# A change to a kernel

A Trainium2 kernel in raw Bass. Each change is traced through the code before it is run; then its result is given, and at the end why.

## The inputs

From the reference program:

~~~python
kernel_name = 'mk_conv_attn_hybrid_d2_conv_nchw128_a9adb0'
~~~

The reference program's inputs, by name, type and shape:

~~~text
x: float32 [2, 128, 48, 48]
L0_conv_Wx: float32 [128, 128]
L0_conv_bx: float32 [128]
L0_conv_Wp: float32 [128, 128]
L0_conv_bp: float32 [128]
L0_conv_f_conv_w: float32 [64, 4]
L0_conv_f_conv_b: float32 [64]
L0_conv_f_Wd: float32 [64, 64]
L0_conv_f_bd: float32 [64]
L0_conv_f_WB: float32 [64, 64]
L0_conv_f_WC: float32 [64, 64]
L0_conv_f_Alog: float32 [64, 64]
L0_conv_f_D: float32 [64]
L0_conv_r_conv_w: float32 [64, 4]
L0_conv_r_conv_b: float32 [64]
L0_conv_r_Wd: float32 [64, 64]
L0_conv_r_bd: float32 [64]
L0_conv_r_WB: float32 [64, 64]
L0_conv_r_WC: float32 [64, 64]
L0_conv_r_Alog: float32 [64, 64]
L0_conv_r_D: float32 [64]
L1_attn_w_qkv: float32 [128, 3072]
L1_attn_w_out: float32 [1024, 128]
L1_attn_b_out: float32 [128]
L1_ffn_router_w: float32 [128, 8]
L1_ffn_router_b: float32 [8]
L1_ffn_expert_w: float32 [8, 128, 128]
L1_ffn_expert_b: float32 [8, 128]
~~~

## The kernel

This version passes the check below. Parts that the changes do not touch are left out, as marked.

~~~python
from contextlib import ExitStack
import concourse.bass as bass
from concourse import mybir
ALU = mybir.AluOpType
ACT = mybir.ActivationFunctionType
AX = mybir.AxisListType
F32 = mybir.dt.float32
F16 = mybir.dt.float16
BF16 = mybir.dt.bfloat16
ds = bass.ds
P = 128
NB = 2
L = 48 * 48
NT = L // P
TT = NB * NT
W = 384
NC = L // W
D2 = P // 2
NS = 64
TAPS = 4
NG = 4
GS = NS // NG
NPAIR = NS // 2
H = 8
E = 8
SCALE = float(P) ** -0.5
BANK = 512
class Mem:
    def __init__(self, nc, ctx):
        self.nc, self.ctx = nc, ctx
    def sb(self, name, shape, dt=F32):
        return self.ctx.enter_context(self.nc.sbuf_tensor(name, shape, dt))
    def ps(self, name, shape, dt=F32):
        return self.ctx.enter_context(self.nc.psum_tensor(name, shape, dt))
    def sem(self, name):
        return self.ctx.enter_context(self.nc.semaphore(name))
def load_phase(nc, m, dram, sbuf):
    loaded = m.sem("loaded")
    n = len(sbuf)
    with nc.Block() as block:
        @block.sync
        def _(sp):
            for name in sbuf:
                sp.dma_start(sbuf[name][:], dram[name]).then_inc(loaded, 16)
            sp.wait_ge(loaded, 16 * n)
def stem_phase(nc, m, s):
    xin, u, xt, delta, dx = s["xin"], s["u"], s["xt"], s["delta"], s["dx"]
    par, ident = s["par"], s["ident"]
    bx, cb, bd, dd = (par[:, k:k + 1] for k in (0, 1, 2, 3))
    taps = [par[:, 4 + k:5 + k] for k in range(TAPS)]
    xg = delta
    stats = m.sb("gn_stats", [P, NB, NC, 6])
    mv = m.sb("gn_mv", [P, NB, 2])
    moments = m.sb("gn_moments", [P, NB, 2])
    group = m.sb("gn_group", [P, NB, 2])
    gvar = m.sb("gn_var", [P, NB])
    rstd = m.sb("gn_rstd", [P, NB])
    eps = m.sb("gn_eps", [P, 1])
    gps = m.ps("gn_ps", [P, BANK])
    proj = m.ps("proj_ps", [P, 4, BANK])
    dve = m.sem("stem_dve")
    stats_in = m.sem("moments_ready")
    group_ps = m.sem("group_ready")
    var_in = m.sem("gvar_ready")
    std_in = m.sem("gstd_ready")
    xg_in = m.sem("xg_ready")
    u_ps = m.sem("u_ps_ready")
    u_in = m.sem("u_ready")
    v_in = m.sem("conv_ready")
# ... lines 70 to 76 left out
    const_in = m.sem("stem_const")
    with nc.Block() as block:
        @block.vector
        def _(v):
            count = 0
            def link(ins):
                nonlocal count
                count += 1
                ins.then_inc(dve, 1)
                v.wait_ge(dve, count)
            nc.vector.memset(eps[:], 1e-5).then_inc(const_in, 1)
            nc.vector.memset(u[:, :, 0:TAPS - 1], 0.0)
            nc.vector.memset(s["state"][:], 0.0)
            for b in range(NB):
                for c in range(NC):
                    last = nc.vector.bn_stats(stats[:, b, c, :], xin[:, b, c * W:(c + 1) * W])
            link(last)
            for b in range(NB):
                last = nc.vector.bn_aggr(mv[:, b, :], stats[:, b, :, :])
            link(last)
            nc.vector.tensor_copy(moments[:, :, 0], mv[:, :, 0])
            link(nc.vector.tensor_tensor(moments[:, :, 1], mv[:, :, 0], mv[:, :, 0], ALU.mult))
            nc.vector.tensor_tensor(moments[:, :, 1], moments[:, :, 1], mv[:, :, 1],
                                    ALU.add).then_inc(stats_in, 1)
            v.wait_ge(group_ps, 1)
            link(nc.vector.tensor_copy(group[:], gps[:, 0:2 * NB].rearrange("p (b k) -> p b k", b=NB)))
            link(nc.vector.tensor_tensor(gvar[:], group[:, :, 0], group[:, :, 0], ALU.mult))
            nc.vector.tensor_tensor(gvar[:], group[:, :, 1], gvar[:], ALU.subtract).then_inc(var_in, 1)
            v.wait_ge(std_in, 1)
            link(nc.vector.reciprocal(rstd[:], gvar[:]))
            for b in range(NB):
                nc.vector.tensor_scalar(xg[:, b, :], xin[:, b, :], group[:, b, 0:1], rstd[:, b:b + 1],
                                        ALU.subtract, ALU.mult).then_inc(xg_in, 1)
            for b in range(NB):
                v.wait_ge(u_in, 2 * NC * (b + 1))
                link(nc.vector.tensor_scalar(xt[:, b, :], u[:, b, 0:L], taps[0], cb, ALU.mult, ALU.add))
                for k in range(1, TAPS):
                    ins = nc.vector.scalar_tensor_tensor(out=xt[:, b, :], in0=u[:, b, k:k + L], scalar=taps[k],
                                                         in1=xt[:, b, :], op0=ALU.mult, op1=ALU.add)
                    if k < TAPS - 1:
                        link(ins)
                ins.then_inc(v_in, 1)
            for b in range(NB):
                v.wait_ge(z_exp, b + 1)
                scr = s["scratch"][:, b, :]
                link(nc.vector.tensor_scalar(scr, dx[:, b, :], 1.0, None, ALU.add))
                nc.vector.scalar_tensor_tensor(out=dx[:, b, :], in0=scr, scalar=1.0, in1=dx[:, b, :],
                                               op0=ALU.subtract, op1=ALU.subtract).then_inc(u1_in, 1)
                v.wait_ge(u1_in, b + 1)
                link(nc.vector.tensor_tensor(delta[:, b, :], delta[:, b, :], dx[:, b, :], ALU.subtract))
                v.wait_ge(ln_in, b + 1)
                link(nc.vector.tensor_tensor(delta[:, b, :], delta[:, b, :], scr, ALU.add))
                link(nc.vector.tensor_tensor(dx[:, b, :], delta[:, b, :], xt[:, b, :], ALU.mult))
        @block.tensor
        def _(pe):
            pe.wait_ge(stats_in, 1)
            nc.tensor.matmul(gps[:, 0:2 * NB], s["gavg"][:], moments[:].rearrange("p b k -> p (b k)"),
                             start=True, stop=True).then_inc(group_ps, 1)
            for b in range(NB):
                pe.wait_ge(xg_in, b + 1)
                for c in range(NC):
                    k = b * NC + c
                    if k >= 4:
                        pe.wait_ge(u_in, 2 * (k - 3))
                    nc.tensor.matmul(proj[:, k % 4, 0:W], s["wxT"][:], xg[:, b, c * W:(c + 1) * W],
                                     start=True, stop=True).then_inc(u_ps, 1)
            for b in range(NB):
                pe.wait_ge(xt_in, b + 1)
                for c in range(NC):
                    k = b * NC + c
                    if k < 4:
                        pe.wait_ge(u_in, 2 * NB * NC)
                    else:
                        pe.wait_ge(z_used, k - 3)
                    nc.tensor.matmul(proj[:, k % 4, 0:W], s["wd"][:], xt[:, b, c * W:(c + 1) * W],
                                     start=True, stop=True).then_inc(z_ps, 1)
        @block.scalar
        def _(act):
            act.wait_ge(const_in, 1)
            act.wait_ge(var_in, 1)
            nc.scalar.activation(gvar[:], gvar[:], ACT.Sqrt, bias=eps[:]).then_inc(std_in, 1)
            for b in range(NB):
                for c in range(NC):
                    k = b * NC + c
                    act.wait_ge(u_ps, k + 1)
                    lo = TAPS - 1 + c * W
                    nc.scalar.activation(u[0:D2, b, lo:lo + W], proj[0:D2, k % 4, 0:W], ACT.Identity,
                                         bias=bx[0:D2]).then_inc(u_in, 1)
                    hi = TAPS - 1 + L - 1 - c * W
                    nc.scalar.activation(u[D2:P, b, hi - W + 1:hi + 1][:, ::-1], proj[D2:P, k % 4, 0:W],
                                         ACT.Identity, bias=bx[D2:P]).then_inc(u_in, 1)
            for b in range(NB):
                act.wait_ge(v_in, b + 1)
                nc.scalar.activation(xt[:, b, :], xt[:, b, :], ACT.Silu).then_inc(xt_in, 1)
            for b in range(NB):
                act.wait_ge(xt_in, b + 1)
                for c in range(NC):
                    k = b * NC + c
                    act.wait_ge(z_ps, k + 1)
                    cols = slice(c * W, (c + 1) * W)
                    nc.scalar.activation(dx[:, b, cols], proj[:, k % 4, 0:W], ACT.Abs,
                                         bias=bd).then_inc(z_abs, 1)
                    nc.scalar.activation(delta[:, b, cols], proj[:, k % 4, 0:W], ACT.Relu,
                                         bias=bd).then_inc(z_used, 1)
                act.wait_ge(z_abs, NC * (b + 1))
                nc.scalar.activation(dx[:, b, :], dx[:, b, :], ACT.Exp, scale=-1.0).then_inc(z_exp, 1)
            for b in range(NB):
                act.wait_ge(u1_in, b + 1)
                nc.scalar.activation(s["scratch"][:, b, :], s["scratch"][:, b, :], ACT.Ln).then_inc(ln_in, 1)
            nc.scalar.activation(s["alog"][:], s["alog"][:], ACT.Exp).then_inc(const_in, 1)
            act.wait_ge(const_in, 2)
            nc.scalar.mul(s["aneg"][:], s["alog"][:], -1.0)
        @block.gpsimd
        def _(pool):
            nc.gpsimd.tensor_scalar(s["dd"][:], ident[:], dd, None, ALU.mult)
            nc.gpsimd.tensor_copy(s["sel"][:], s["sel32"][:])
def split_phase(nc, m, s, b):
    xt, parts = s["xt"], s["parts"]
    ps = m.ps(f"bc_ps{b}", [P, 4, 2, BANK])
    rest = m.sb(f"bc_rest{b}", [P, 4, 2, W])
    ps_ready = m.sem(f"bc_ps_ready{b}")
    first = m.sem(f"first_part{b}")
    rest_in = m.sem(f"rest_ready{b}")
    second = m.sem(f"second_part{b}")
    third = m.sem(f"third_part{b}")
    jobs = [(g, c) for g in range(2 * NG) for c in range(0, NC, 2)]
    def out(g, c, rows):
        return parts[rows, g, c * W:(c + 2) * W].rearrange("p (j w) -> p j w", j=2)
    with nc.Block() as block:
        @block.tensor
        def _(pe):
            for k, (g, c) in enumerate(jobs):
                if k >= 4:
                    pe.wait_ge(rest_in, k - 3)
                for j in range(2):
                    mm = nc.tensor.matmul(ps[:, k % 4, j, 0:W], s["bcw"][:, g, :],
                                          xt[:, b, (c + j) * W:(c + j + 1) * W], start=True, stop=True)
                mm.then_inc(ps_ready, 1)
        @block.scalar
        def _(act):
            for k, (g, c) in enumerate(jobs):
                act.wait_ge(ps_ready, k + 1)
                nc.scalar.copy(out(g, c, slice(0, P)), ps[:, k % 4, :, 0:W]).then_inc(first, 1)
                if k >= 1:
                    g1, c1 = jobs[k - 1]
                    act.wait_ge(rest_in, k)
                    nc.scalar.copy(out(g1, c1, slice(D2, P)), rest[D2:P, (k - 1) % 4]).then_inc(second, 1)
            act.wait_ge(rest_in, len(jobs))
            nc.scalar.copy(out(*jobs[-1], slice(D2, P)), rest[D2:P, (len(jobs) - 1) % 4]).then_inc(second, 1)
        @block.vector
        def _(v):
            for k, (g, c) in enumerate(jobs):
                v.wait_ge(first, k + 1)
                if k >= 4:
                    v.wait_ge(third, k - 3)
                nc.vector.tensor_tensor(rest[D2:P, k % 4], ps[D2:P, k % 4, :, 0:W], out(g, c, slice(D2, P)),
                                        ALU.subtract).then_inc(rest_in, 1)
        @block.gpsimd
        def _(pool):
            rows = slice(96, P)
            for k, (g, c) in enumerate(jobs):
                pool.wait_ge(second, k + 1)
                nc.gpsimd.tensor_tensor(out(g, c, rows), rest[rows, k % 4], out(g, c, rows),
                                        ALU.subtract).then_inc(third, 1)
def scan_phase(nc, m, s, b):
    xt, delta, dx, u = s["xt"], s["delta"], s["dx"], s["u"]
    parts, sel, aneg, state = s["parts"], s["sel"], s["aneg"], s["state"]
    bps = m.ps(f"b_ps{b}", [P, 2, BANK])
    cps = m.ps(f"c_ps{b}", [P, 2, BANK])
    da = m.ps(f"da_ps{b}", [P, 2, BANK])
    yps = m.ps(f"y_ps{b}", [P, BANK])
    dbx = m.sb(f"dbx{b}", [P, 2, 2, W])
    hh = m.sb(f"h{b}", [P, 2, 2, W])
    csb = m.sb(f"c_sb{b}", [P, 2, 2, W])
    prod = m.sb(f"ch{b}", [P, 2, 2, W])
    names = ("b_ready", "c_ready", "c_copied", "da_ready", "dbx_ready", "scanned", "prod_ready",
             "state_saved", "summed", "y_taken")
    (b_ready, c_ready, c_copied, da_ready, dbx_ready, scanned, prod_ready,
     state_saved, summed, y_taken) = (m.sem(f"{n}{b}") for n in names)
    last_pair = NC * NPAIR - 1
    def pairs(engine, step):
        for c in range(NC):
            head = 1 if c else 3
            for q in range(head):
                step(c, q, q % 2, c * NPAIR + q)
            with engine.Fori(head // 2, NPAIR // 2 - 2) as k:
                q = 2 * k + 1
                step(c, q, 1, c * NPAIR + q)
                step(c, q + 1, 0, c * NPAIR + q + 1)
            for q in range(NPAIR - 3, NPAIR):
                step(c, q, q % 2, c * NPAIR + q)
    with nc.Block() as block:
        @block.tensor
        def _(pe):
            def broadcast(c, q, n, base, ps, used, ready):
                if not (isinstance(n, int) and n < 1):
                    pe.wait_ge(used, n)
                if isinstance(q, int):
                    c, q = (c + 1, q - NPAIR) if q >= NPAIR else (c, q)
                    g, i = q // (GS // 2), q % (GS // 2)
                    rhs = parts[:, base + g, c * W:(c + 1) * W]
                    lhs = [sel[:, (2 * i + j) * P:(2 * i + j + 1) * P] for j in range(2)]
                else:
                    g, i = q // (GS // 2), q % (GS // 2)
                    flat = parts[:].rearrange("p g l -> p (g l)")
                    rhs = flat[:, ds(g * L + (base * L + c * W), W)]
                    lhs = [sel[:, ds(i * (2 * P) + j * P, P)] for j in range(2)]
                for j in range(2):
                    mm = nc.tensor.matmul(ps[:, j, 0:W], lhs[j], rhs, start=True, stop=True)
                mm.then_inc(ready, 1)
            def broadcast_b(c, q, n):
                if not (isinstance(n, int) and n > last_pair):
                    broadcast(c, q, n, 0, bps, dbx_ready, b_ready)
            def broadcast_c(c, q, n):
                if not (isinstance(n, int) and n > last_pair):
                    broadcast(c, q, n, NG, cps, c_copied, c_ready)
            def add(par, n, closes=False):
                pe.wait_ge(prod_ready, n + 1)
                for j in range(2):
                    mm = nc.tensor.matmul(yps[:, 0:W], s["ident"][:], prod[:, par, j, :],
                                          start=False, stop=closes and j == 1)
                mm.then_inc(summed, 1)
            def step(c, q, par, n):
                first = isinstance(q, int) and q == 0
                broadcast_c(c, q + 1, n + 1)
                broadcast_b(c, q + 2, n + 2)
                if first:
                    if c >= 1:
                        add(1 - par, n - 1, closes=True)
                        pe.wait_ge(y_taken, 2 * c)
                    nc.tensor.matmul(yps[:, 0:W], s["dd"][:], xt[:, b, c * W:(c + 1) * W],
                                     start=True, stop=False)
                else:
                    add(1 - par, n - 1)
            broadcast_b(0, 0, 0)
            broadcast_c(0, 0, 0)
            broadcast_b(0, 1, 1)
            pairs(pe, step)
            add(1, last_pair, closes=True)
        @block.scalar
        def _(act):
            def take_y(c):
                act.wait_ge(summed, (c + 1) * NPAIR)
                lo, hi = TAPS - 1 + c * W, TAPS - 1 + L - 1 - c * W
                nc.scalar.copy(u[0:D2, b, lo:lo + W], yps[0:D2, 0:W]).then_inc(y_taken, 1)
                nc.scalar.copy(u[D2:P, b, hi - W + 1:hi + 1][:, ::-1], yps[D2:P, 0:W]).then_inc(y_taken, 1)
            def step(c, q, par, n):
                early = isinstance(n, int) and n < 1
                for j in range(2):
                    if not early:
                        act.wait_ge(scanned, 2 * n - 1 + j)
                    nc.scalar.activation(da[:, j, 0:W], delta[:, b, c * W:(c + 1) * W], ACT.Exp,
                                         scale=aneg[:, 2 * q + j:2 * q + j + 1] if isinstance(q, int)
                                         else aneg[:, ds(2 * q + j, 1)]).then_inc(da_ready, 1)
                act.wait_ge(c_ready, n + 1)
                if not (isinstance(n, int) and n < 2):
                    act.wait_ge(prod_ready, n - 1)
                nc.scalar.copy(csb[:, par], cps[:, :, 0:W]).then_inc(c_copied, 1)
                if c >= 1 and isinstance(q, int) and q == 0:
                    take_y(c - 1)
            pairs(act, step)
            take_y(NC - 1)
        @block.vector
        def _(v):
            def times_b(c, par, n):
                v.wait_ge(b_ready, n + 1)
                dxc = dx[:, b, c * W:(c + 1) * W].rearrange("p (o w) -> p o w", o=1).broadcast_to([P, 2, W])
                nc.vector.tensor_tensor(dbx[:, par], bps[:, :, 0:W], dxc, ALU.mult).then_inc(dbx_ready, 1)
            def step(c, q, par, n):
                if not (isinstance(n, int) and n < 2):
                    v.wait_ge(state_saved, n - 1)
                v.wait_ge(dbx_ready, n + 1)
                for j in range(2):
                    v.wait_ge(da_ready, 2 * n + 1 + j)
                    initial = state[:, 2 * q + j:2 * q + j + 1] if isinstance(q, int) else \
                        state[:, ds(2 * q + j, 1)]
                    nc.vector.tensor_tensor_scan(hh[:, par, j, :], da[:, j, 0:W], dbx[:, par, j, :],
                                                 initial if c else 0.0, ALU.mult,
                                                 ALU.add).then_inc(scanned, 1)
                    if j == 0 and not (isinstance(n, int) and n == last_pair):
                        if not (isinstance(n, int) and n < 1):
                            v.wait_ge(scanned, 2 * n)
                        times_b(c + (isinstance(q, int) and q == NPAIR - 1), 1 - par, n + 1)
            times_b(0, 0, 0)
            pairs(v, step)
        @block.gpsimd
        def _(pool):
            def step(c, q, par, n):
                pool.wait_ge(scanned, 2 * n + 2)
                pool.wait_ge(c_copied, n + 1)
                if not (isinstance(n, int) and n < 2):
                    pool.wait_ge(summed, n - 1)
                nc.gpsimd.tensor_tensor(prod[:, par], hh[:, par], csb[:, par], ALU.mult).then_inc(prod_ready, 1)
                keep = state[:, 2 * q:2 * q + 2] if isinstance(q, int) else state[:, ds(2 * q, 2)]
                nc.gpsimd.tensor_copy(keep, hh[:, par, :, W - 1]).then_inc(state_saved, 1)
            pairs(pool, step)
def token_phase(nc, m, s):
    t, u, xin, ident = s["t"], s["u"], s["xin"], s["ident"]
    tok_hi, tok_lo, xT_hi, xT_lo = s["tok_hi"], s["tok_lo"], s["xT_hi"], s["xT_lo"]
    tps = m.ps("t_ps", [P, 2, 4, P])
    xps = m.ps("xh_ps", [P, 2, 4, P])
    stats = m.sb("ln1_stats", [P, TT, 6])
    mv = m.sb("ln1_mv", [P, TT, 2])
    std = m.sb("ln1_std", [P, TT])
    rstd = m.sb("ln1_rstd", [P, TT])
    eps = m.sb("ln1_eps", [P, 1])
    xh = m.sb("xh", [P, TT, P])
    t_ps = m.sem("t_ps_ready")
    t_in = m.sem("t_ready")
    st = m.sem("ln1_stats_ready")
    mv_in = m.sem("ln1_mv_ready")
    std_in = m.sem("ln1_std_ready")
    rstd_in = m.sem("ln1_rstd_ready")
    xh_in = m.sem("xh_ready")
    ones_in = m.sem("xh_ones")
    hi_in = m.sem("tok_hi_ready")
    x_ps = m.sem("xT_ps_ready")
    xhi = m.sem("xT_hi_ready")
    xlo = m.sem("xT_lo_ready")
    NQ = TT // 4
    with nc.Block() as block:
        @block.tensor
        def _(pe):
            for k in range(NQ):
                if k >= 2:
                    pe.wait_ge(t_in, k - 1)
                for r in range(4):
                    b, i = divmod(4 * k + r, NT)
                    lo = TAPS - 1 + i * P
                    nc.tensor.matmul(tps[:, k % 2, r, :], u[:, b, lo:lo + P], s["wpT"][:],
                                     start=True, stop=False)
                    mm = nc.tensor.matmul(tps[:, k % 2, r, :], xin[:, b, i * P:(i + 1) * P], ident[:],
                                          start=False, stop=True)
                mm.then_inc(t_ps, 1)
            pe.wait_ge(ones_in, 1)
            for k in range(NQ):
                if k >= 2:
                    pe.wait_ge(xlo, k - 1)
                for r in range(4):
                    mm = nc.tensor.transpose(xps[:, k % 2, r, :], xh[:, 4 * k + r, :], ident[:])
                mm.then_inc(x_ps, 1)
        @block.vector
        def _(v):
            nc.vector.memset(eps[:], 1e-5)
            for k in range(NQ):
                v.wait_ge(t_ps, k + 1)
                bp = s["rows"][:, 0:P].rearrange("p (o c) -> p o c", o=1).broadcast_to([P, 4, P])
                nc.vector.tensor_tensor(t[:, 4 * k:4 * k + 4, :], tps[:, k % 2], bp, ALU.add).then_inc(t_in, 1)
            v.wait_ge(t_in, NQ)
            for k in range(TT):
                last = nc.vector.bn_stats(stats[:, k, :], t[:, k, :])
            last.then_inc(st, 1)
            v.wait_ge(st, 1)
            for k in range(TT):
                last = nc.vector.bn_aggr(mv[:, k, :], stats[:, k, :])
            last.then_inc(mv_in, 1)
            v.wait_ge(std_in, 1)
            nc.vector.reciprocal(rstd[:], std[:]).then_inc(rstd_in, 1)
            v.wait_ge(rstd_in, 1)
            for k in range(TT):
                last = nc.vector.tensor_scalar(xh[:, k, :], t[:, k, :], mv[:, k, 0:1], rstd[:, k:k + 1],
                                               ALU.subtract, ALU.mult)
            last.then_inc(xh_in, 1)
            v.wait_ge(xh_in, 1)
            nc.vector.memset(xh[:, :, 0], 1.0).then_inc(ones_in, 1)
            bo = s["rows"][:, P:2 * P].rearrange("p (o c) -> p o c", o=1).broadcast_to([P, TT, P])
            nc.vector.tensor_tensor(t[:], t[:], bo, ALU.add)
            for k in range(NQ):
                v.wait_ge(xhi, k + 1)
                cols = slice(4 * k * P, (4 * k + 4) * P)
                nc.vector.tensor_tensor(xT_lo[:, cols], xps[:, k % 2].rearrange("p r t -> p (r t)"),
                                        xT_hi[:, cols], ALU.subtract).then_inc(xlo, 1)
        @block.scalar
        def _(act):
            act.wait_ge(mv_in, 1)
            nc.scalar.activation(std[:], mv[:, :, 1], ACT.Sqrt, bias=eps[:]).then_inc(std_in, 1)
            for k in range(NQ):
                act.wait_ge(x_ps, k + 1)
                nc.scalar.copy(xT_hi[:, 4 * k * P:(4 * k + 4) * P],
                               xps[:, k % 2].rearrange("p r t -> p (r t)")).then_inc(xhi, 1)
        @block.gpsimd
        def _(pool):
            pool.wait_ge(ones_in, 1)
            nc.gpsimd.tensor_copy(tok_hi[:], xh[:]).then_inc(hi_in, 1)
            pool.wait_ge(hi_in, 1)
            nc.gpsimd.tensor_tensor(tok_lo[:], xh[:], tok_hi[:], ALU.subtract)
def weight_phase(nc, m, s):
    wqkvT, wo = s["wqkvT"], s["wo"]
# ... lines 465 to 476 left out
    all_in = m.sem("m_allbig_ready")
    with nc.Block() as block:
        @block.vector
        def _(v):
            count = 0
            def link(ins):
                nonlocal count
                count += 1
                ins.then_inc(step_in, 1)
                v.wait_ge(step_in, count)
            for k in range(3):
                for h in range(H):
                    last = nc.vector.tensor_scalar(dT[:, k, h, :], wqkvT[:, k, h, :], wqkvT[:, k, h, 0:1],
                                                   None, ALU.subtract)
            last.then_inc(d_in, 1)
            nc.vector.memset(vo[:], 0.0)
            v.wait_ge(w_ps, 1)
            qk = wps[:, 0:2].rearrange("p a r e -> p (a r) e")
            nc.vector.tensor_reduce(ext[:, 0, :], qk, AX.X, ALU.max)
            link(nc.vector.tensor_reduce(ext[:, 1, :], qk, AX.X, ALU.min))
            nc.vector.scalar_tensor_tensor(out=big[:], in0=ext[:, 1, :], scalar=-1.0, in1=ext[:, 0, :],
                                           op0=ALU.mult, op1=ALU.max).then_inc(big_in, 1)
            v.wait_ge(all_in, 1)
            link(nc.vector.tensor_scalar(allbig[:], allbig[:], 1e-30, None, ALU.max))
            link(nc.vector.reciprocal(inv[:], allbig[:]))
            nc.vector.tensor_scalar(escale[:], allbig[:], SCALE, None, ALU.mult)
            for h in range(H):
                last = nc.vector.tensor_scalar(mn[:, h, :], wps[:, h // 4, h % 4, :], inv[:, h:h + 1], None,
                                               ALU.mult)
            link(last)
            link(nc.vector.tensor_copy(m_hi[:], mn[:].rearrange("p h e -> p (h e)")))
            nc.vector.tensor_tensor(m_lo[:], mn[:].rearrange("p h e -> p (h e)"), m_hi[:], ALU.subtract)
            v.wait_ge(w_ps, 2)
            nc.vector.tensor_copy(vo[:, :, 0:P], wps[:, 2:4].rearrange("p a r e -> p (a r) e"))
            nc.vector.memset(vo[0:1, :, P:P + 1], 1.0)
            nc.vector.tensor_copy(s["ident16"][:], s["ident"][:])
        @block.tensor
        def _(pe):
            pe.wait_ge(d_in, 1)
            for h in range(H):
                mm = nc.tensor.matmul(wps[:, h // 4, h % 4, :], dT[:, 0, h, :], dT[:, 1, h, :],
                                      start=True, stop=True)
            mm.then_inc(w_ps, 1)
            for h in range(H):
                mm = nc.tensor.matmul(wps[:, 2 + h // 4, h % 4, :], dT[:, 2, h, :], wo[:, h, :],
                                      start=True, stop=True)
            mm.then_inc(w_ps, 1)
        @block.gpsimd
        def _(pool):
            pool.wait_ge(big_in, 1)
            nc.gpsimd.partition_all_reduce(allbig[:], big[:], P, bass.bass_isa.ReduceOp.max).then_inc(all_in, 1)
def attention_phase(nc, m, s):
    t, xT_hi, xT_lo, tok_hi, tok_lo = s["t"], s["xT_hi"], s["xT_lo"], s["tok_hi"], s["tok_lo"]
    m_hi, m_lo, vo, escale, ident16 = s["m_hi"], s["m_lo"], s["vo"], s["escale"], s["ident16"]
    NF = NB * H * NC
    KP = NT // 2
    RING = 3 * NC
    TC = W // P
# ... lines 535 to 549 left out
    OW = P + 1
# ... lines 551 to 573 left out
    def image(F):
        return F // (H * NC)
    def at(F):
        return (F % RING) * W
    def tile(F):
        return image(F) * NT + (F % NC) * TC
    def head(F):
        return (F // NC) % H
    LEAD = 2 * NC
    MLEAD = NC
    def schedule(engine, body):
        def turn(G, half, proj=True, mx=True, row=True, main=True, prev=True):
            body(G, half, proj, mx, row, main, prev)
        for G in range(2):
            turn(G, G, mx=False, row=False, main=False, prev=False)
        with engine.Fori(1, MLEAD // 2) as k:
            G = 2 * k
# ... lines 591 to 594 left out
        with engine.Fori((MLEAD + 2) // 2, LEAD // 2) as k:
            G = 2 * k
# ... lines 597 to 600 left out
        with engine.Fori((LEAD + 2) // 2, NF // 2) as k:
            G = 2 * k
            turn(G, 0)
            turn(G + 1, 1)
        with engine.Fori(NF // 2, (NF + MLEAD) // 2) as k:
            G = 2 * k
# ... lines 607 to 610 left out
        with engine.Fori((NF + MLEAD + 2) // 2, (NF + LEAD) // 2) as k:
            G = 2 * k
            turn(G, 0, proj=False, mx=False, row=False)
            turn(G + 1, 1, proj=False, mx=False, row=False)
    def wait(engine, sem, value):
        if not isinstance(value, int) or value > 0:
            engine.wait_ge(sem, value)
    with nc.Block() as block:
        @block.tensor
        def _(pe):
            def misc_free(G, user, proj, row, prev):
                if user == "out" and row:
                    pe.wait_ge(row_in, G - MLEAD)
                elif user != "proj" and proj:
                    pe.wait_ge(qh_in, G + 1)
                    pe.wait_ge(ql_in, G + 1)
                elif prev:
                    wait(pe, o_in, G - LEAD - 1)
                    if isinstance(G, int) and G == LEAD + 1:
                        pe.wait_ge(row_in, G - MLEAD - 1)
                elif row:
                    pe.wait_ge(row_in, G - MLEAD - 1)
                    pe.wait_ge(ql_in, G)
                elif not (isinstance(G, int) and G == 0):
                    pe.wait_ge(qh_in, G)
                    pe.wait_ge(ql_in, G)
            def project(G):
                cols = ds(image(G) * L + (G % NC) * W, W)
                w = ds(head(G) * P, P)
                nc.tensor.matmul(misc[:, 0:W], m_hi[:, w], xT_hi[:, cols], start=True, stop=False)
                nc.tensor.matmul(misc[:, 0:W], m_hi[:, w], xT_lo[:, cols], start=False, stop=False)
                nc.tensor.matmul(misc[:, 0:W], m_lo[:, w], xT_hi[:, cols], start=False,
                                 stop=True).then_inc(q_ps, 1)
            def weighted_sum(kp, F, n):
                if kp == 0:
# ... lines 646 to 648 left out
                for j in range(2):
# ... lines 650 to 653 left out
                    mm = nc.tensor.matmul(pvps[:, 0:W], tok_lo[:, keys], hi, start=False,
                                          stop=kp == KP - 1 and j == 1)
                mm.then_inc(pv_done, 1)
            def output(F, par):
                pe.wait_ge(z_in, F + 1)
                w = ds(head(F) * OW, OW)
                for i in range(TC):
                    mm = nc.tensor.matmul(out_ps[:, i, :], z[:, par, i * P:(i + 1) * P], vo_flat[:, w],
                                          start=True, stop=True)
                mm.then_inc(o_ps, 1)
            def body(G, half, proj, mx, row, main, prev):
                F, M, R = G - LEAD, G - MLEAD, G - MLEAD - 1
                for kp in range(KP):
                    n, nm = F * KP + kp, M * KP + kp
                    if kp == 0 and proj:
                        misc_free(G, "proj", proj, row, prev)
                        project(G)
                    if kp == 3 and row:
                        misc_free(G, "row", proj, row, prev)
                        pe.wait_ge(mneg_in, R + 1)
                        for i in range(TC):
                            mm = nc.tensor.matmul(misc[0:1, i * P:(i + 1) * P], mneg[:, 1 - half, i:i + 1],
                                                  ident16[:], start=True, stop=True)
                        mm.then_inc(row_ps, 1)
                    if kp == 5 and prev:
                        misc_free(G, "out", proj, row, prev)
                        output(F - 1, 1 - half)
                    if main:
# ... lines 682 to 687 left out
                        for j in range(2):
                            keys = ds(k0 + (2 * kp + j) * P, P)
                            o = sps[:, sb, j, 0:W]
                            nc.tensor.matmul(o, xT_hi[:, keys], q_hi[:, q], start=True, stop=False)
                            nc.tensor.matmul(o, xT_hi[:, keys], q_lo[:, q], start=False, stop=False)
                            mm = nc.tensor.matmul(o, xT_lo[:, keys], q_hi[:, q], start=False, stop=True)
                        mm.then_inc(s_ready, 1)
                    if mx:
# ... lines 696 to 699 left out
                        for j in range(2):
                            keys = ds(image(M) * L + (2 * (kp % 3) + j) * W, W)
                            mm = nc.tensor.matmul(mps[:, j, 0:W], q_hi[:, q], xT_hi[:, keys],
                                                  start=True, stop=True)
                        mm.then_inc(mx_ps, 1)
                    if kp >= 2 and main:
                        weighted_sum(kp - 2, F, n - 2)
                    elif kp < 2 and prev:
                        weighted_sum(kp + KP - 2, F - 1, n - 2)
            schedule(pe, body)
# ... lines 710 to 714 left out
        def _(act):
            def take_z(F, par):
                act.wait_ge(pv_done, (F + 1) * KP)
                wait(act, o_ps, F)
                nc.scalar.copy(z[:, par, :], pvps[:, 0:W]).then_inc(z_in, 1)
            def body(G, half, proj, mx, row, main, prev):
                F, R = G - LEAD, G - MLEAD - 1
                if main:
                    nc.scalar.copy(scale[:, half:half + 1], escale[:, ds(head(F), 1)]).then_inc(scale_in, 1)
                    act.wait_ge(scale_in, F + 1)
                for kp in range(KP):
                    if kp == 0 and proj:
                        act.wait_ge(q_ps, G + 1)
                        nc.scalar.copy(q_hi[:, ds(at(G), W)], misc[:, 0:W]).then_inc(qh_in, 1)
                    if kp == 2 and prev:
                        take_z(F - 1, 1 - half)
                    if kp == 3 and row:
                        act.wait_ge(row_ps, R + 1)
                        nc.scalar.copy(q_hi[0:1, ds(at(R), W)], misc[0:1, 0:W]).then_inc(row_in, 1)
                    if main:
                        n = F * KP + kp
                        src = sps[:, (half + kp) % 2, :, 0:W]
                        sc = scale[:, half:half + 1]
                        act.wait_ge(s_ready, n + 1)
                        wait(act, pv_done, n - 2)
                        nc.scalar.activation(p_hi[:, kp % 3], src, ACT.Exp, scale=sc).then_inc(exp_hi, 1)
                        wait(act, lo_in, n - 2)
                        nc.scalar.activation(p32[:, kp % 3], src, ACT.Exp, scale=sc).then_inc(exp_in, 1)
            schedule(act, body)
            take_z(NF - 1, 1)
        @block.vector
        def _(v):
            def add_output(F, par):
                v.wait_ge(o_ps, F + 1)
                nc.vector.reciprocal(rl[:, par, :], out_ps[:, :, P]).then_inc(rl_in, 1)
                v.wait_ge(rl_in, F + 1)
                for i in range(TC):
                    tok = t_flat[:, ds((tile(F) + i) * P, P)]
                    ins = nc.vector.scalar_tensor_tensor(out=tok, in0=out_ps[:, i, 0:P],
                                                         scalar=rl[:, par, i:i + 1], in1=tok,
                                                         op0=ALU.mult, op1=ALU.add)
                ins.then_inc(o_in, 1)
            def body(G, half, proj, mx, row, main, prev):
                F, M, R = G - LEAD, G - MLEAD, G - MLEAD - 1
                if row:
                    v.wait_ge(mx_part, (R + 1) * KP)
                    nc.vector.tensor_reduce(mx_sb[:, 1 - half, :], mxp[:, 1 - half], AX.X,
                                            ALU.max).then_inc(mx_in, 1)
                    v.wait_ge(mx_in, R + 1)
                    nc.vector.tensor_scalar(mneg[:, 1 - half, :], mx_sb[:, 1 - half, :], -1.0, None,
                                            ALU.mult).then_inc(mneg_in, 1)
                for kp in range(KP):
                    n, nm = F * KP + kp, M * KP + kp
                    if mx:
                        v.wait_ge(mx_ps, nm + 1)
                        nc.vector.tensor_reduce(mxp[:, half, kp // 3, kp % 3:kp % 3 + 1], mps[:, :, 0:W],
                                                AX.XY, ALU.max).then_inc(mx_part, 1)
                    if kp == 0 and proj:
                        v.wait_ge(qh_in, G + 1)
                        cols = ds(at(G), W)
                        nc.vector.tensor_tensor(q_lo[:, cols], misc[:, 0:W], q_hi[:, cols],
                                                ALU.subtract).then_inc(ql_in, 1)
                    if kp == 5 and prev:
                        add_output(F - 1, 1 - half)
                    if main:
                        v.wait_ge(exp_in, n + 1)
                        wait(v, pv_done, n - 2)
                        nc.vector.tensor_tensor(p_lo[:, kp % 3], p32[:, kp % 3], p_hi[:, kp % 3],
                                                ALU.subtract).then_inc(lo_in, 1)
            schedule(v, body)
            add_output(NF - 1, 1)
def expert_phase(nc, m, s, out):
# ... lines 787 to 795 left out
    before = m.sb("before", [P, E, E])
# ... lines 797 to 821 left out
    NQ = TT // 4
    with nc.Block() as block:
        @block.vector
        def _(v):
            count = 0
            def link(ins):
                nonlocal count
                count += 1
                ins.then_inc(dve, 1)
                v.wait_ge(dve, count)
            nc.vector.memset(eps[:], 1e-5)
            link(nc.vector.memset(before[:], 0.0))
            for e in range(1, E):
                nc.vector.memset(before[:, e, 0:e], 1.0)
            for k in range(TT):
                last = nc.vector.bn_stats(stats[:, k, :], t[:, k, :])
            link(last)
            for k in range(TT):
                last = nc.vector.bn_aggr(mv[:, k, :], stats[:, k, :])
            last.then_inc(mv_in, 1)
            v.wait_ge(std_in, 1)
            link(nc.vector.reciprocal(rstd[:], std[:]))
            for k in range(TT):
                ins = nc.vector.tensor_scalar(x2[:, k, :], t[:, k, :], mv[:, k, 0:1], rstd[:, k:k + 1],
                                              ALU.subtract, ALU.mult)
                if k % 4 == 3:
                    ins.then_inc(x2_in, 1)
            v.wait_ge(r_ps, 1)
            rb = s["rows"][:, 2 * P:2 * P + E].rearrange("p (o c) -> p o c", o=1).broadcast_to([P, TT, E])
            link(nc.vector.tensor_tensor(lg[:], rps[:, 0:TT * E].rearrange("p (t e) -> p t e", t=TT), rb,
                                         ALU.add))
            link(nc.vector.tensor_reduce(top[:], lg[:], AX.X, ALU.max))
            full = [P, TT, E, E]
            topb = top[:].rearrange("p (t o) -> p t o", o=1).broadcast_to([P, TT, E])
            nc.vector.tensor_tensor(ex[:], lg[:], topb, ALU.subtract).then_inc(sub_in, 1)
            mine = lg[:].rearrange("p t (e o) -> p t e o", o=1).broadcast_to(full)
            other = lg[:].rearrange("p t (o j) -> p t o j", o=1).broadcast_to(full)
            pre = before[:].rearrange("p (o e) j -> p o e j", o=1).broadcast_to(full)
            nc.vector.tensor_tensor(gt[:], other, mine, ALU.is_gt)
            link(nc.vector.tensor_tensor(eq[:], other, mine, ALU.is_equal))
            link(nc.vector.tensor_tensor(eq[:], eq[:], pre, ALU.mult))
            link(nc.vector.tensor_tensor(gt[:], gt[:], eq[:], ALU.add))
            link(nc.vector.tensor_reduce(rank[:], gt[:], AX.X, ALU.add))
            v.wait_ge(ex_in, 1)
            link(nc.vector.scalar_tensor_tensor(out=ex[:], in0=rank[:], scalar=2.0, in1=ex[:],
                                                op0=ALU.is_lt, op1=ALU.mult))
            link(nc.vector.tensor_reduce(den[:], ex[:], AX.X, ALU.add))
            link(nc.vector.reciprocal(den[:], den[:]))
            denb = den[:].rearrange("p (t o) -> p t o", o=1).broadcast_to([P, TT, E])
            nc.vector.tensor_tensor(wgt[:], ex[:], denb, ALU.mult).then_inc(w_in, 1)
            v.wait_ge(w_in, 1)
            for k in range(0, TT, 2):
                for e in range(E):
                    if e % 4 == 0:
                        v.wait_ge(e_ps, k + 1 + e // 4)
                    for r in range(2):
                        if e:
                            v.wait_ge(e_used, k * E + 2 * e + r - 1)
                        nc.vector.scalar_tensor_tensor(
                            out=t[:, k + r, :], in0=eps_ps[:, r, e // 4, (e % 4) * P:(e % 4 + 1) * P],
                            scalar=wgt[:, k + r, e:e + 1], in1=t[:, k + r, :], op0=ALU.mult,
                            op1=ALU.add).then_inc(e_used, 1)
        @block.tensor
        def _(pe):
            for k in range(NQ):
                pe.wait_ge(x2_in, k + 1)
                if k >= 2:
                    pe.wait_ge(a_used, k - 1)
                for r in range(4):
                    mm = nc.tensor.transpose(aps[:, k % 2, r * P:(r + 1) * P], x2[:, 4 * k + r, :], ident[:])
                mm.then_inc(a_ps, 1)
            pe.wait_ge(a_used, NQ)
            for k in range(TT):
                mm = nc.tensor.matmul(rps[:, k * E:(k + 1) * E], x2T[:, k, :], s["rw"][:], start=True,
                                      stop=True)
            mm.then_inc(r_ps, 1)
            def experts(k):
                for j in range(2):
                    if k >= 2:
                        pe.wait_ge(e_used, (k - 2) * E + (j + 1) * E)
                    for r in range(2):
                        mm = nc.tensor.matmul(eps_ps[:, r, j, :], x2T[:, k + r, :],
                                              s["ew"][:, 4 * j:4 * j + 4, :].rearrange("p e c -> p (e c)"),
                                              start=True, stop=True)
                    mm.then_inc(e_ps, 1)
            def result(k):
                pe.wait_ge(a_used, NQ + NQ + k - 1 if k >= 1 else 2 * NQ)
                pe.wait_ge(e_used, (4 * k + 4) * E)
                for r in range(4):
                    i = 4 * k + r
                    o = aps[:, k % 2, r * P:(r + 1) * P]
                    nc.tensor.matmul(o, t[:, i, :], ident[:], start=True, stop=False)
                    mm = nc.tensor.matmul(o, s["eb"][:], wT[:, i * P:(i + 1) * P], start=False, stop=True)
                mm.then_inc(a_ps, 1)
            experts(0)
            pe.wait_ge(w_in, 1)
            for k in range(NQ):
                pe.wait_ge(a_used, NQ + k - 1)
                for r in range(4):
                    mm = nc.tensor.transpose(aps[0:E, k % 2, r * P:(r + 1) * P], wgt[:, 4 * k + r, :],
                                             ident[:])
                mm.then_inc(a_ps, 1)
            for k in range(2, TT, 2):
                experts(k)
                if k % 4 == 0:
                    result(k // 4 - 1)
            result(NQ - 1)
        @block.scalar
        def _(act):
            act.wait_ge(mv_in, 1)
            nc.scalar.activation(std[:], mv[:, :, 1], ACT.Sqrt, bias=eps[:]).then_inc(std_in, 1)
            for k in range(NQ):
                act.wait_ge(a_ps, k + 1)
                nc.scalar.copy(x2T[:, 4 * k:4 * k + 4, :].rearrange("p r t -> p (r t)"),
                               aps[:, k % 2, :]).then_inc(a_used, 1)
            act.wait_ge(sub_in, 1)
            nc.scalar.activation(ex[:], ex[:], ACT.Exp).then_inc(ex_in, 1)
            for k in range(NQ):
                act.wait_ge(a_ps, NQ + k + 1)
                nc.scalar.copy(wT[:, 4 * k * P:(4 * k + 4) * P], aps[0:E, k % 2, :]).then_inc(a_used, 1)
            for k in range(NQ):
                act.wait_ge(a_ps, 2 * NQ + k + 1)
                if k >= 2:
                    act.wait_ge(stored[k % 2], 16 * SPL[k - 2])
                nc.scalar.copy(ob[:, k % 2, :], aps[:, k % 2, :]).then_inc(a_used, 1)
        @block.sync
        def _(sp):
            for k in range(NQ):
                sp.wait_ge(a_used, 2 * NQ + k + 1)
                for b, lo, hi in SPANS[k]:
                    off = lo - 4 * k * P
                    sp.dma_start(out[b, :, lo - b * L:hi - b * L],
                                 ob[:, k % 2, off:off + hi - lo]).then_inc(stored[k % 2], 16)
            for k in (NQ - 2, NQ - 1):
                sp.wait_ge(stored[k % 2], 16 * SPL[k])
def spans(k):
    lo, hi = 4 * k * P, (4 * k + 4) * P
    return [(b, max(lo, b * L), min(hi, (b + 1) * L)) for b in range(NB)
            if max(lo, b * L) < min(hi, (b + 1) * L)]
SPANS = [spans(k) for k in range(TT // 4)]
SPL = [sum(len(x) for x in SPANS[k % 2:k + 1:2]) for k in range(TT // 4)]
def hybrid_kernel(nc, dram, out):
    with ExitStack() as ctx:
        m = Mem(nc, ctx)
        s = {"ident": m.sb("ident", [P, P]), "t": None}
# ... lines 967 to 970 left out
        s["wpT"] = m.sb("wpT", [P, P])
        with ExitStack() as outer:
            mo = Mem(nc, outer)
            s["xin"] = mo.sb("xin", [P, NB, L])
            s["u"] = mo.sb("u", [P, NB, L + TAPS - 1])
            with ExitStack() as inner:
                mi = Mem(nc, inner)
                for name, shape in (("par", [P, 8]), ("alog", [P, NS]), ("aneg", [P, NS]), ("wxT", [P, P]),
# ... lines 979 to 982 left out
                for name in ("xt", "delta", "dx"):
                    s[name] = mi.sb(name, [P, NB, L])
                with ExitStack() as part:
                    mp = Mem(nc, part)
                    s["scratch"] = mp.sb("scratch", [P, NB, L])
                    s["sel32"] = mp.sb("sel32", [P, GS * P])
                    first = ("xin", "gavg", "wxT", "par", "ident", "wd", "alog", "sel32", "bcw", "wpT", "rows",
                             "rw", "ew", "eb")
                    load_phase(nc, mp, dram, {k: s[k] for k in first})
                    stem_phase(nc, mp, s)
                with ExitStack() as part:
                    s["parts"] = Mem(nc, part).sb("parts", [P, 2 * NG, L], BF16)
                    for b in range(NB):
                        with ExitStack() as one:
                            split_phase(nc, Mem(nc, one), s, b)
                        with ExitStack() as one:
                            scan_phase(nc, Mem(nc, one), s, b)
            raise_t = Mem(nc, outer)
            token_out(nc, raise_t, s, dram, out)
def token_out(nc, mo, s, dram, out):
# ... lines 1003 to 1005 left out
    for name in ("xT_hi", "xT_lo"):
        s[name] = mo.sb(name, [P, TT * P], F16)
    with ExitStack() as part:
        token_phase(nc, Mem(nc, part), s)
    with ExitStack() as heads:
# ... lines 1011 to 1031 left out
    par = np.zeros((P, 8), f32)
# ... lines 1033 to 1064 left out
def kernel(**inputs):
    import numpy as np
    from concourse import bacc
    from concourse.bass_utils import run_bass_kernel_spmd
    nc = bacc.Bacc("TRN2", target_bir_lowering=False, num_devices=1)
    arrays = {f"in_{k}": np.ascontiguousarray(v) for k, v in _layout(inputs).items()}
    dram = {k[3:]: nc.dram_tensor(k, a.shape, mybir.dt.from_np(a.dtype), kind="ExternalInput").ap()
            for k, a in arrays.items()}
    out = nc.dram_tensor("out", (NB, P, L), F32, kind="ExternalOutput").ap()
    hybrid_kernel(nc, dram, out)
    r = run_bass_kernel_spmd(nc, [arrays], core_ids=[0])
    return r.results[0]["out"].reshape(NB, P, 48, 48)
~~~

## The check

Each version is built for the chip and then run in the instruction-level simulator with its race detector on. The run must end, and the outputs must be finite and agree with the reference within bounds. A version can fail by a data race, a semaphore race, a deadlock, NaN or inf, wrong values, a read of memory that it has not written, or a refusal by the build. The simulator fills memory that was never written with NaN and refuses most reads of bytes that still belong to an earlier tile. The race detector takes semaphore waits and drains, with what follows from them, as order. Queue order serves between TensorE's matmuls and transposes, except in the row-tile case below; on another engine it does not order a compute instruction's write after an earlier compute instruction's read, whatever the distance. It also counts as data races, when nothing orders them, two engines on one PSUM bank and 32-partition quadrant, reads included; two matmuls from different row tiles of one tiling mode into one bank and quadrant; and two Pool instructions in which different Q7 cores both read or both write the same 16 partitions, the cores being counted from each operand's start partition. A wait on an engine's compute instruction covers its earlier compute instructions. Most reads of SBUF or PSUM bytes last written under another tensor's name are refused, padding included.

## Change 1, to the kernel above

~~~diff
--- before.py
+++ after.py
@@ -21,6 +21,7 @@
 NG = 4
 GS = NS // NG
 NPAIR = NS // 2
+NH = 4
 H = 8
 E = 8
 SCALE = float(P) ** -0.5
@@ -246,7 +247,7 @@
     da = m.ps(f"da_ps{b}", [P, 2, BANK])
     yps = m.ps(f"y_ps{b}", [P, BANK])
     dbx = m.sb(f"dbx{b}", [P, 2, 2, W])
-    hh = m.sb(f"h{b}", [P, 2, 2, W])
+    hh = m.sb(f"h{b}", [P, NH, 2, W])
     csb = m.sb(f"c_sb{b}", [P, 2, 2, W])
     prod = m.sb(f"ch{b}", [P, 2, 2, W])
     names = ("b_ready", "c_ready", "c_copied", "da_ready", "dbx_ready", "scanned", "prod_ready",
@@ -256,15 +257,14 @@
     last_pair = NC * NPAIR - 1
     def pairs(engine, step):
         for c in range(NC):
-            head = 1 if c else 3
+            head = 1 if c else 1 + NH
             for q in range(head):
-                step(c, q, q % 2, c * NPAIR + q)
-            with engine.Fori(head // 2, NPAIR // 2 - 2) as k:
-                q = 2 * k + 1
-                step(c, q, 1, c * NPAIR + q)
-                step(c, q + 1, 0, c * NPAIR + q + 1)
-            for q in range(NPAIR - 3, NPAIR):
-                step(c, q, q % 2, c * NPAIR + q)
+                step(c, q, q % NH, c * NPAIR + q)
+            with engine.Fori(head // NH, NPAIR // NH - 1) as k:
+                for i in range(1, NH + 1):
+                    step(c, NH * k + i, i % NH, c * NPAIR + NH * k + i)
+            for q in range(NPAIR - NH + 1, NPAIR):
+                step(c, q, q % NH, c * NPAIR + q)
     with nc.Block() as block:
         @block.tensor
         def _(pe):
@@ -296,13 +296,15 @@
                     mm = nc.tensor.matmul(yps[:, 0:W], s["ident"][:], prod[:, par, j, :],
                                           start=False, stop=closes and j == 1)
                 mm.then_inc(summed, 1)
-            def step(c, q, par, n):
+            def step(c, q, buf, n):
                 first = isinstance(q, int) and q == 0
-                broadcast_c(c, q + 1, n + 1)
+                par = buf % 2
+                if first and c >= 1:
+                    add(1 - par, n - 1, closes=True)
                 broadcast_b(c, q + 2, n + 2)
+                broadcast_c(c, q + 2, n + 2)
                 if first:
                     if c >= 1:
-                        add(1 - par, n - 1, closes=True)
                         pe.wait_ge(y_taken, 2 * c)
                     nc.tensor.matmul(yps[:, 0:W], s["dd"][:], xt[:, b, c * W:(c + 1) * W],
                                      start=True, stop=False)
@@ -311,6 +313,7 @@
             broadcast_b(0, 0, 0)
             broadcast_c(0, 0, 0)
             broadcast_b(0, 1, 1)
+            broadcast_c(0, 1, 1)
             pairs(pe, step)
             add(1, last_pair, closes=True)
         @block.scalar
@@ -320,7 +323,7 @@
                 lo, hi = TAPS - 1 + c * W, TAPS - 1 + L - 1 - c * W
                 nc.scalar.copy(u[0:D2, b, lo:lo + W], yps[0:D2, 0:W]).then_inc(y_taken, 1)
                 nc.scalar.copy(u[D2:P, b, hi - W + 1:hi + 1][:, ::-1], yps[D2:P, 0:W]).then_inc(y_taken, 1)
-            def step(c, q, par, n):
+            def step(c, q, buf, n):
                 early = isinstance(n, int) and n < 1
                 for j in range(2):
                     if not early:
@@ -328,10 +331,11 @@
                     nc.scalar.activation(da[:, j, 0:W], delta[:, b, c * W:(c + 1) * W], ACT.Exp,
                                          scale=aneg[:, 2 * q + j:2 * q + j + 1] if isinstance(q, int)
                                          else aneg[:, ds(2 * q + j, 1)]).then_inc(da_ready, 1)
-                act.wait_ge(c_ready, n + 1)
-                if not (isinstance(n, int) and n < 2):
-                    act.wait_ge(prod_ready, n - 1)
-                nc.scalar.copy(csb[:, par], cps[:, :, 0:W]).then_inc(c_copied, 1)
+                    if j == 0:
+                        act.wait_ge(c_ready, n + 1)
+                        if not (isinstance(n, int) and n < 2):
+                            act.wait_ge(prod_ready, n - 1)
+                        nc.scalar.copy(csb[:, buf % 2], cps[:, :, 0:W]).then_inc(c_copied, 1)
                 if c >= 1 and isinstance(q, int) and q == 0:
                     take_y(c - 1)
             pairs(act, step)
@@ -342,15 +346,16 @@
                 v.wait_ge(b_ready, n + 1)
                 dxc = dx[:, b, c * W:(c + 1) * W].rearrange("p (o w) -> p o w", o=1).broadcast_to([P, 2, W])
                 nc.vector.tensor_tensor(dbx[:, par], bps[:, :, 0:W], dxc, ALU.mult).then_inc(dbx_ready, 1)
-            def step(c, q, par, n):
-                if not (isinstance(n, int) and n < 2):
-                    v.wait_ge(state_saved, n - 1)
+            def step(c, q, buf, n):
+                par = buf % 2
+                if not (isinstance(n, int) and n < NH):
+                    v.wait_ge(state_saved, n - NH + 1)
                 v.wait_ge(dbx_ready, n + 1)
                 for j in range(2):
                     v.wait_ge(da_ready, 2 * n + 1 + j)
                     initial = state[:, 2 * q + j:2 * q + j + 1] if isinstance(q, int) else \
                         state[:, ds(2 * q + j, 1)]
-                    nc.vector.tensor_tensor_scan(hh[:, par, j, :], da[:, j, 0:W], dbx[:, par, j, :],
+                    nc.vector.tensor_tensor_scan(hh[:, buf, j, :], da[:, j, 0:W], dbx[:, par, j, :],
                                                  initial if c else 0.0, ALU.mult,
                                                  ALU.add).then_inc(scanned, 1)
                     if j == 0 and not (isinstance(n, int) and n == last_pair):
@@ -361,14 +366,15 @@
             pairs(v, step)
         @block.gpsimd
         def _(pool):
-            def step(c, q, par, n):
+            def step(c, q, buf, n):
+                par = buf % 2
                 pool.wait_ge(scanned, 2 * n + 2)
                 pool.wait_ge(c_copied, n + 1)
                 if not (isinstance(n, int) and n < 2):
                     pool.wait_ge(summed, n - 1)
-                nc.gpsimd.tensor_tensor(prod[:, par], hh[:, par], csb[:, par], ALU.mult).then_inc(prod_ready, 1)
+                nc.gpsimd.tensor_tensor(prod[:, par], hh[:, buf], csb[:, par], ALU.mult).then_inc(prod_ready, 1)
                 keep = state[:, 2 * q:2 * q + 2] if isinstance(q, int) else state[:, ds(2 * q, 2)]
-                nc.gpsimd.tensor_copy(keep, hh[:, par, :, W - 1]).then_inc(state_saved, 1)
+                nc.gpsimd.tensor_copy(keep, hh[:, buf, :, W - 1]).then_inc(state_saved, 1)
             pairs(pool, step)
 def token_phase(nc, m, s):
     t, u, xin, ident = s["t"], s["u"], s["xin"], s["ident"]
~~~

### Trace

1. The hunks in order.
 - New `NH = 4`.
 - `hh` grows from `[P, 2, 2, W]` to `[P, NH, 2, W]`.
 - `pairs` unrolls by four, its third argument becoming `q % NH`.
 - PE `step`: `par = buf % 2`, the closing `add` is moved ahead of the broadcasts, and C is broadcast two pairs ahead, after B (`cps`, `c_copied`, `c_ready`).
 - PE prologue gains `broadcast_c(0, 1, 1)`.
 - ACT: the C copy moves between the two `da` activations.
 - DVE: `state_saved` wait becomes `n - NH + 1`, and scans write `hh[:, buf]`.
 - Pool reads `hh[:, buf]`, with `par` for `prod` and `csb`.

2. Coverage of `pairs`. NPAIR is 32 and NC is 6. For c = 0, `head` is 5, so q = 0..4. `Fori(1, 7)` gives k = 1..6, q = 4k+1..4k+4, that is 5..28. The tail gives 29, 30, 31. For c ≥ 1, `head` is 1, `Fori(0, 7)` gives 1..28, and the tail follows. In the loop `i % NH` for i = 1..4 is 1, 2, 3, 0, equal to q % 4. Since c*32 is a multiple of 4, buf is also n % 4 and `buf % 2` is n % 2. Every pair is met once by all four engines.

3. Are symbolic indices in bounds? The highest symbolic q is 28, so the lookahead q+2 is 30: g = 3, i = 6. There the `sel` slice ends at 6*256+128+128 = 1792; the largest i, 7, ends at 7*256+128+128 = 2048 of 2048. The C offset is 3L+4L+5W with length W, inside 8L. Crossing into the next chunk happens only at q = 30 and 31, both Python ints, where `(c + 1, q - NPAIR)` applies. For n = 190 and 191 the guard `n > last_pair` skips. The smallest symbolic n is 5, so `n - NH + 1` is at least 2; integer n = 4 waits for 1.

4. `hh` reuse. Pair n writes slot n % 4, last read by Pool for pair n-4. DVE waits `state_saved` ≥ n-3, meaning saves 0..n-4 finished; the save follows the product on Pool, and a wait covers earlier instructions of that engine. At n = 4 the value 1 means save 0. At n = 33 it is 30, covering pair 29. Both j halves are written in full before Pool's `scanned` ≥ 2n+2, so no unwritten slot is read.

5. Does the looser wait leave `state` stale? Chunk c pair q reads what pair n-32 saved, and `state_saved` ≥ n-3 includes that save. In the other direction, Pool overwrites the state columns only after `scanned` ≥ 2n+2, after both scans read them. The loosened wait holds for both uses.

6. `cps` reuse. Broadcast n+2 waits `c_copied` ≥ n+2, so copies 0..n+1 have completed before either bank is rewritten. ACT's copy n waits `c_ready` ≥ n+1, which is broadcast n. Prologue: broadcast 0 has no wait, broadcast 1 waits for copy 0. Step 0 then waits `c_copied` ≥ 2 for broadcast 2. One pair is held in `cps` at a time.

7. Could PE step n starve, since it now waits for copy n+1 before `add(n-1)`? Copy n+1 needs `da(n+1, 0)`, hence `scanned` ≥ 2n+1, plus `c_ready` ≥ n+2 from PE step n-1, and `prod_ready` ≥ n. Product n-1 needs `scanned` ≥ 2n, `c_copied` ≥ n and `summed` ≥ n-2. Adds up to n-2 were issued through step n-1, so `summed` reaches n-1 already. Scan (n,0) needs `da_ready` 2n+1, `dbx_ready` n+1 and `state_saved` n-3. None depends on `add(n-1)`.
 At start: `times_b(0)` gives `dbx_ready` 1, da(0,0) and copy 0 follow, C1 is broadcast, scan (0,0) runs, `times_b(1)` gives 2, and ACT's da(1,0) and copy 1 follow after da(0,1). `prod_ready` is not waited on for n < 2.

8. The chunk boundary, n = 32. ACT step 32 ends with `take_y(0)`, waiting `summed` ≥ 32, that is `add(31)`. PE step 32 wants copy 33, behind `take_y`. With the add still after the broadcasts this would be a cycle, but the diff issues `add(1 - par, n - 1, closes=True)` first. That add needs product 31: scans to 64, copy 31 and `summed` ≥ 30, all available. Then `take_y` runs, copy 33 follows, and `y_taken` ≥ 2 precedes the `dd` matmul with start=True. B33 was broadcast in step 31 and C33 likewise, so copy 33 has its input. The boundary closes, and c = 5 (n = 160) has the same values shifted.

9. ACT ordering. Copy n now precedes `da(n, 1)`. It waits `prod_ready` ≥ n-1, product n-2, which needs only `scanned` 2n-2, copy n-2 and `summed` n-3. PE's `add(n-4)` sits in step n-3, whose broadcast waits for copy n-2, already issued. No route leads to `da(n, 1)`. `csb` slot n % 2 was read by product n-2, covered by that same wait; product n waits `c_copied` ≥ n+1.

10. `da` banks and `dbx`. `da(n, j)` waits `scanned` ≥ 2n-1+j, exactly the previous scan of bank j, so ACT and DVE do not meet on a bank. `times_b(n+1)` writes slot 1-par, last read by the scans of n-1; `scanned` ≥ 2n covers them. `bps` is rewritten after `dbx_ready` ≥ n+2. All are correct with the derived parity.

11. `prod` and `yps`. Product n waits `summed` ≥ n-1, so add n-2 has read its slot. The adds use 1-par for n-1; the final `add(1, 191)` has 191 odd. `take_y(5)` waits 192. `take_y` reads the finished sum under `summed`, and the restart follows both copies.

12. Resources and legality. `hh` adds 6144 bytes per partition. The visible scan tensors total about 156 KiB (`xin`, `u`, three work tensors, `parts`, four ring buffers), and the small weights some 18 KiB. The Trainium skill's SBUF page gives about 208 KiB usable, leaving a wide margin although some allocations are left out. PSUM stays at 7 banks. Pool touches only SBUF. Each semaphore keeps one incrementing engine. Four steps per loop body use the same kinds of register expressions as before; the Trainium skill does not say how many registers the builder has.

13. Weighing: no fault was found. The riskiest new access is the two-ahead `cps` broadcast at a chunk's first pair, closed by the early closing `add`, which frees `take_y` and hence copy n+1. The four-slot `hh` is closed by `state_saved` ≥ n-3. The forecast is a pass, with small residue on the builder's handling of the larger loop bodies.

Verdict before the run: it passes the check (chance of passing: 91 in 100).

### Result

The version passed the check.

## Why change 1 passed

A near version deadlocked:

~~~text
DeadlockException: Deadlock detected!
simulate(): machine quiescent with 23 timeline(s) still parked — deadlock:
  Core 0: PE waits for ACT, ACT waits for PE.
  The program has branches, so an instruction said to be still to come may never run.
  Core 0: PE is stuck at I-881 (Matmult, kernel.py:285): c_copied0 (Sem125) is 33 and must be >= 34. ACT I-2179 (TensorCopy, kernel.py:337) would add 1, but comes 9 instructions after I-2148, where ACT is stuck; 38 more instructions would add to it.
  Core 0: ACT is stuck at I-2148 (TensorCopy, kernel.py:323): summed0 (Sem131) is 31 and must be >= 32. PE I-885 (Matmult, kernel.py:296) would add 1, but comes 3 instructions after I
~~~

From that version to this one:

~~~diff
--- before.py
+++ after.py
@@ -300,9 +300,10 @@
                 first = isinstance(q, int) and q == 0
                 par = buf % 2
+                if first and c >= 1:
+                    add(1 - par, n - 1, closes=True)
                 broadcast_b(c, q + 2, n + 2)
                 broadcast_c(c, q + 2, n + 2)
                 if first:
                     if c >= 1:
-                        add(1 - par, n - 1, closes=True)
                         pe.wait_ge(y_taken, 2 * c)
                     nc.tensor.matmul(yps[:, 0:W], s["dd"][:], xt[:, b, c * W:(c + 1) * W],
~~~

The riskiest place is the first pair of a chunk. There ACT runs `take_y(c - 1)` after its C copy, waiting `summed` ≥ 32c, while PE's `broadcast_c(c, q + 2, n + 2)` now waits `c_copied` ≥ n + 2, a copy that comes after `take_y`.

At n = 32 the near version issues that broadcast before `add(1 - par, n - 1, closes=True)`. Its message shows PE at `c_copied0` 33, needing 34: copies 0 to 32 are done and copy 33 is missing. ACT stands in `take_y(0)` at `summed0` 31, needing 32: add 31 is missing, and PE would issue it only after the blocked matmul. Each holds what the other needs.

The passing version puts the closing add first. Product 31 needs 64 scans, copy 31 and `summed` ≥ 30, none behind `take_y`. So add 31 brings `summed` to 32, both halves of `yps` are copied, copy 33 follows, and the broadcast proceeds.

The kernel before the change was protected by its shorter lead: `broadcast_c(c, q + 1, n + 1)` needed only 33, and copy 32 precedes `take_y`.

The deciding rule comes from the code: each engine's block runs in program order, so a wait holds back everything after it. The message confirms it.

On a chip. No chip run of this version is shown, and a pass in the simulator leaves that open.

The trace in hindsight. The forecast was right. Step 8 decided it: it found the cycle at n = 32, said that "With the add still after the broadcasts this would be a cycle", and closed it with the early add; the near run shows just that. The recount of step 12 agrees: 159768 bytes for the visible scan tensors, about 156 KiB, and 6144 bytes of growth. Its "small weights some 18 KiB" rested partly on left-out allocations. The result settles that space and its open doubt about registers in the four-step loop bodies: the build accepted both.

To carry over. When a producer's lookahead over a shared buffer grows by one, recheck each chunk boundary: the copy it now waits for may sit behind a drain that needs an instruction the producer issues only after that wait.
